# A change to a kernel

A Trainium2 kernel in raw Bass. Each change is traced through the code before it is run; then its result is given, and at the end why.

## The inputs

From the reference program:

~~~python
kernel_name = 'mk_audio_tower_d1_tok_audfeat512_r4_81dd2d'
~~~

The reference program's inputs, by name, type and shape:

~~~text
x: float32 [32, 125, 24]
L0_tok_W: float32 [128, 120]
L0_tok_b: float32 [128]
L0_tok_gamma: float32 [128]
L0_tok_beta: float32 [128]
L0_attn_Wq: float32 [128, 128]
L0_attn_bq: float32 [128]
L0_attn_Wk: float32 [128, 128]
L0_attn_bk: float32 [128]
L0_attn_Wv: float32 [128, 128]
L0_attn_bv: float32 [128]
L0_attn_Wo: float32 [128, 128]
L0_attn_bo: float32 [128]
L0_ffn_gate_w: float32 [16, 128]
L0_ffn_re_w1: float32 [16, 128, 512]
L0_ffn_re_b1: float32 [16, 512]
L0_ffn_re_w2: float32 [16, 512, 128]
L0_ffn_re_b2: float32 [16, 128]
L0_ffn_se_w1: float32 [2, 128, 512]
L0_ffn_se_b1: float32 [2, 512]
L0_ffn_se_w2: float32 [2, 512, 128]
L0_ffn_se_b2: float32 [2, 128]
~~~

## The kernel

This version passes the check below. Parts that the changes do not touch are left out, as marked.

~~~python
from contextlib import ExitStack
import concourse.bass as bass
from concourse import mybir
P = 128
F32 = mybir.dt.float32
ALU = mybir.AluOpType
ACT = mybir.ActivationFunctionType
# ... lines 8 to 15 stand in the diff
        out[name] = (at, at + width)
        at += width
    return out, at
def count(n, most):
    if isinstance(n, int):
        return None if n <= 0 else min(n, most)
    return n
def build(nc, xT, tok_w, columns, wide, rows, re_w1, re_w2, se_w1, se_w2, re_b2, se_b2, re_b1, out):
    D, B, T = xT.shape
    CTX = tok_w.shape[0] // D
    S = T - CTX + 1
    C = tok_w.shape[1]
    H, DH = 8, 16
    HP = 2 * DH
    G = H * HP // P
    E, _, F = re_w1.shape
    SH = se_w1.shape[0]
    EX = E + SH
    FB = F // P
    K = 4
    CB = 4
    NCH = B // CB
    CW = CB * S
    N = B * S
# ... lines 40 to 45 stand in the diff
    col_at, col_n = spans(COLUMNS)
    wide_at, wide_n = spans(WIDE)
    row_at, row_n = spans(ROWS)
    with ExitStack() as ctx:
        def sb(name, shape):
            return ctx.enter_context(nc.sbuf_tensor(name, shape, F32))
        def sem(name):
            return ctx.enter_context(nc.semaphore(name))
        cols_sb = sb("cols_sb", [P, col_n])
        wide_sb = sb("wide_sb", [P, wide_n])
        rows_sb = sb("rows_sb", [1, row_n])
        tokw_sb = sb("tokw_sb", [CTX * D, C])
        w_all = sb("w_all", [P, E, WE])
        w1_sb = sb("w1_sb", [P, SH, F])
        w2_sb = sb("w2_sb", [P, SH, FB, C])
        b2_sb = sb("b2_sb", [EX, C])
        xt_all = sb("xt_all", [P, B, S])
        store = sb("store", [P, B * C])
        hid_t = store[:, 0:B * S].rearrange("p (b s) -> p b s", b=B)
        x2_all = store[0:S, :].rearrange("p (b c) -> p b c", b=B)
        y_all = sb("y_all", [S, B, C])
# ... lines 67 to 82 left out
        w_t = sb("w_t", [P, 4, WE])
        w_flat = w_t[:, :, :].rearrange("p n w -> p (n w)")
        prob = w_flat[0:S, 0:16 * S].rearrange("s (p h n t) -> s p h n t", p=2, h=2, n=4)
        prob_t = w_flat[0:S, 16 * S:32 * S].rearrange("s (p h n t) -> s p h n t", p=2, h=2, n=4)
        hg_t = sb("hg_t", [P, 4, FB, TS])
        k_t = hg_t[:, :, :, :].rearrange("p n f t -> p (n f t)")[:, 0:4 * G * S].rearrange("p (n g s) -> p n g s", n=4, g=G)
        q_sb = sb("q_sb", [S, 2, H, DH])
        kden = sb("kden", [S, 2, H])
# ... lines 91 to 97 stand in the diff
        orec = sb("orec", [S, 2, H])
        onorm = sb("onorm", [S, 2, H, DH])
# ... lines 100 to 102 left out
        BE = B * E
        pick = w_flat[0:S, 0:K * BE].rearrange("s (k b e) -> s k b e", k=K, b=B)
        logits, left, hit = (w_flat[0:S, (K + n) * BE:(K + n + 1) * BE].rearrange("s (b e) -> s b e", b=B)
                             for n in range(3))
        h_flat = hg_t[:, :, :, :].rearrange("p n f t -> p (n f t)")
        chosen = h_flat[0:S, 0:BE].rearrange("s (b e) -> s b e", b=B)
        upto = h_flat[0:S, BE:3 * BE].rearrange("s (n b e) -> s n b e", n=2, b=B)
        top = sb("top", [S, K, B])
        first = sb("first", [S, B])
        zsum = sb("zsum", [S, B])
        zrec = sb("zrec", [S, B])
        gate_v = sb("gate_v", [S, K, B])
        comb = sb("comb", [S, B, EX])
# ... lines 116 to 122 stand in the diff
        tile_at = sb("tile_at", [S, E])
# ... lines 124 to 139 stand in the diff
        wqv = wide_sb[:, wide_at["wqv"][0]:wide_at["wqv"][1]]
        wo = wide_sb[:, wide_at["wo"][0]:wide_at["wo"][1]]
        gate_w = wide_sb[:, wide_at["gate"][0]:wide_at["gate"][1]]
        head_of = wide_sb[:, wide_at["head_of"][0]:wide_at["head_of"][1]].rearrange("p (g h) -> p g h", g=G)
        rank = wide_sb[0:S, wide_at["rank"][0]:wide_at["rank"][1]]
# ... lines 145 to 151 stand in the diff
        def column(name, n=0):
            at = col_at[name][0] + n
            return cols_sb[:, at:at + 1]
        ps = ctx.enter_context(nc.psum_tensor("ps", [P, 8, 512], F32))
# ... lines 156 to 159 left out
        w_in = sem("w_in")
# ... lines 161 to 218 left out
        x2t_kept = sem("x2t_kept")
        lg_psum = sem("lg_psum")
        lg_sb = sem("lg_sb")
# ... lines 222 to 224 left out
        cb_sb = sem("cb_sb")
        cbt_psum = sem("cbt_psum")
# ... lines 227 to 241 stand in the diff
        up_psum = sem("up_psum")
# ... lines 243 to 256 stand in the diff
                eng.wait_ge(s, n * per if per != 1 else n)
        def slots(eng, slot):
            lo = 4
            hi = B - 4
# ... lines 261 to 269 left out
        def pairs(eng, step, lag, lo):
            for i in range(lo):
                step(i, i % 2)
            with eng.Fori(lo, B - 1, 2) as i:
                for u in range(2):
# ... lines 275 to 290 stand in the diff
        @block.sync
        def _(sp):
            for i in range(CTX):
                sp.dma_start(xt_all[i * D:(i + 1) * D, :, :], xT[:, :, i:i + S]).then_inc(frames_in, 16)
            sp.dma_start(wide_sb[:, :], wide).then_inc(params_in, 16)
            sp.dma_start(rows_sb[:, :], rows).then_inc(params_in, 16)
            for e in range(0, E, 4):
                sp.dma_start(w_all[:, e:e + 4, 0:F], re_w1[e:e + 4].rearrange("e h f -> h e f")).then_inc(w_in, 16)
                for c in range(FB):
                    sp.dma_start(w_all[:, e:e + 4, F + FB + c * C:F + FB + (c + 1) * C],
                                 re_w2[e:e + 4, c * P:(c + 1) * P].rearrange("e p h -> p e h")).then_inc(w_in, 16)
            sp.dma_start(w_all[:, :, F:F + FB], re_b1).then_inc(w_in, 16)
            sp.dma_start(w1_sb[:, :, :], se_w1.rearrange("e h f -> h e f")).then_inc(w_in, 16)
            sp.dma_start(w2_sb[:, :, :, :].rearrange("p e c h -> p (e c) h"),
# ... lines 305 to 339 stand in the diff
        W_ALL = 16 * (E // 4 * (1 + FB) + 1 + 4)
        @block.gpsimd
        def _(pool):
            nc.gpsimd.memset(qpad[:, :, :, :], 0.0).then_inc(pads_zero, 1)
            nc.gpsimd.memset(v_pad[:, :, :, :], 0.0).then_inc(pads_zero, 1)
# ... lines 345 to 351 stand in the diff
            pairs(pool, keep_h2, 0, 0)
            def step(b, p):
                pool.wait_ge(x2_sb, b + 1)
                nc.gpsimd.tensor_copy(x2_all[:, b, :], x2[:, p, :]).then_inc(x2_kept, 1)
# ... lines 356 to 377 stand in the diff
            pe.wait_ge(tokw_in, 32)
            def tok_chunk(c, p):
# ... lines 380 to 388 left out
            def turn_y(b, p):
                pe.wait_ge(yt_sb, b + 1)
                after(pe, st_step, b - 1)
                nc.tensor.transpose(ps[0:S, 2 + p, 0:C], yt[:, p, :], ident).then_inc(y_psum, 1)
# ... lines 393 to 396 left out
            def slot(i, r):
# ... lines 398 to 478 left out
                if lives(i + 2):
# ... lines 480 to 482 left out
                    for g in range(G):
                        mm = nc.tensor.transpose(ps[:, M0, g * S:(g + 1) * S],
# ... lines 485 to 500 left out
            def gate_step(b, p):
# ... lines 502 to 505 left out
                if lives(b - 1):
                    pe.wait_ge(x2t_sb, b)
                    after(pe, lg_sb, b - 2)
# ... lines 509 to 519 stand in the diff
                    after(pe, cbt_sb, b - 1)
                    nc.tensor.transpose(ps[0:EX, 4 + p, 0:S], comb_b[:, p, :], ident_s).then_inc(cbt_psum, 1)
                if lives(b - 1):
                    pe.wait_ge(cbt_sb, b)
                    after(pe, b2_added, b - 2)
# ... lines 525 to 586 stand in the diff
            act.dma_start(cols_sb[:, :], columns).then_inc(tokw_in, 16)
            act.wait_ge(tokw_in, 32)
            with act.Fori(0, NCH - 1, 2) as c0:
                for u in range(2):
                    c = c0 + u
                    act.wait_ge(tok_psum, c + 1)
                    nc.scalar.activation(hid_t[:, bass.ts(c, CB), :].rearrange("p b s -> p (b s)"), ps[:, u, 0:CW],
                                         ACT.Relu, bias=column("tok_b")).then_inc(tok_sb, 1)
            act.wait_ge(bn_var, 1)
            nc.scalar.activation(bn_t[:, 1:2], bn_t[:, 0:1], ACT.Sqrt).then_inc(bn_std, 1)
            def keep_y(b, p):
                act.wait_ge(y_psum, b + 1)
                nc.scalar.copy(y_all[:, b, :], ps[0:S, 2 + p, 0:C]).then_inc(y_sb, 1)
# ... lines 600 to 605 left out
            def slot(i, r):
# ... lines 607 to 657 left out
            def keep_x2t(b, p):
                act.wait_ge(x2t_psum, b + 1)
                after(act, lg_psum, b - 1)
# ... lines 661 to 699 stand in the diff
            dve.wait_ge(tokw_in, 32)
            for c in range(NCH):
# ... lines 702 to 704 left out
            dve.wait_ge(tok_stats, NCH)
            v.bn_aggr(bn_mv[:, :], bn_st[:, :, :]).then_inc(bn_step, 1)
            dve.wait_ge(bn_step, 1)
            v.tensor_scalar(bn_t[:, 0:1], bn_mv[:, 1:2], BN_EPS, None, ALU.add).then_inc(bn_var, 1)
# ... lines 709 to 711 left out
            v.tensor_tensor(bn_t[:, 2:3], bn_t[:, 2:3], column("tok_gamma"), ALU.mult).then_inc(bn_step, 1)
            dve.wait_ge(bn_step, 3)
            v.scalar_tensor_tensor(bn_t[:, 3:4], bn_mv[:, 0:1], bn_t[:, 2:3], column("tok_beta"),
                                   ALU.mult, ALU.subtract).then_inc(bn_step, 1)
# ... lines 716 to 825 left out
            def gate_step(b, p):
                if lives(b):
                    after(dve, x2t_psum, b - 1)
                    after(dve, x2_kept, b - 1)
                    v.tensor_scalar(x2[:, p, :], y_all[:, b, :], mean2[:, bass.ds(b, 1)], rstd2[:, bass.ds(b, 1)],
                                    ALU.subtract, ALU.mult).then_inc(x2_sb, 1)
                if lives(b - 2):
                    dve.wait_ge(lg_psum, b - 1)
                    v.tensor_copy(logits[:, b - 2, :], ps[0:S, 2 + p, 0:E]).then_inc(lg_sb, 1)
            pairs(dve, gate_step, 2, 4)
            dve.wait_ge(lg_sb, B)
            steps = [0]
            def then(ins):
                steps[0] += 1
# ... lines 840 to 880 stand in the diff
                then(v.tensor_tensor(hit[:, :, :], left[:, :, :], top[:, k, :].unsqueeze(2).broadcast_to(wide3),
# ... lines 882 to 886 left out
                then(v.scalar_tensor_tensor(left[:, :, :], pick[:, k, :, :], -3.0e38, left[:, :, :],
                                            ALU.mult, ALU.add))
# ... lines 889 to 894 stand in the diff
                            ALU.subtract).then_inc(g_diff, 1)
# ... lines 896 to 901 left out
            v.tensor_tensor(gate_v[:, :, :], gate_v[:, :, :], first[:, :].unsqueeze(1).broadcast_to([S, K, B]),
                            ALU.subtract).then_inc(g_diff, 1)
# ... lines 904 to 908 left out
            for k in range(K):
                dst = comb[:, :, 0:E] if k == 0 else hit[:, :, :]
# ... lines 911 to 917 stand in the diff
                    v.tensor_copy(comb_b[:, p, :], comb[:, b, :]).then_inc(cb_sb, 1)
                if lives(b - 2):
                    d = b - 2
                    dve.wait_ge(b2_psum, d + 1)
# ... lines 922 to 969 stand in the diff
    from concourse import mybir as mb
    from concourse.bass_utils import run_bass_kernel_spmd
    a = {k: np.asarray(v) for k, v in inputs.items()}
    H, DH = 8, 16
    C = a["L0_tok_W"].shape[0]
    E, _, F = a["L0_ffn_re_w1"].shape
    B, T, D = a["x"].shape
    f32 = np.float32
    def padded_heads(w):
# ... lines 979 to 984 stand in the diff
    b1 = a["L0_ffn_se_b1"].reshape(-1, P).T
    re_b1 = a["L0_ffn_re_b1"].reshape(E, F // P, P).transpose(2, 0, 1)
    columns = np.concatenate([a["L0_tok_b"][:, None], a["L0_tok_gamma"][:, None], a["L0_tok_beta"][:, None],
                              padded_heads(a["L0_attn_bk"]).reshape(2, P).T, b1, a["L0_attn_bv"][:, None]], axis=1)
    wide = np.concatenate([padded_heads(a["L0_attn_Wk"].T), a["L0_attn_Wq"].T, a["L0_attn_Wv"].T, a["L0_attn_Wo"].T,
                           a["L0_ffn_gate_w"].T, np.eye(P, dtype=f32),
                           head_of.transpose(1, 0, 2).reshape(P, 2 * H),
# ... lines 992 to 1007 stand in the diff
~~~

## The check

Each version is built for the chip and then run in the instruction-level simulator with its race detector on. The run must end, and the outputs must be finite and agree with the reference within bounds. A version can fail by a data race, a semaphore race, a deadlock, NaN or inf, wrong values, a read of memory that it has not written, or a refusal by the build. The simulator fills memory that was never written with NaN and refuses most reads of bytes that still belong to an earlier tile. The race detector takes semaphore waits and drains, with what follows from them, as order. Queue order serves between TensorE's matmuls and transposes, except in the row-tile case below; on another engine it does not order a compute instruction's write after an earlier compute instruction's read, whatever the distance. It also counts as data races, when nothing orders them, two engines on one PSUM bank and 32-partition quadrant, reads included; two matmuls from different row tiles of one tiling mode into one bank and quadrant; and two Pool instructions in which different Q7 cores both read or both write the same 16 partitions, the cores being counted from each operand's start partition. A wait on an engine's compute instruction covers its earlier compute instructions. Most reads of SBUF or PSUM bytes last written under another tensor's name are refused, padding included.

## Change 1, to the kernel above

~~~diff
--- before.py
+++ after.py
@@ -8,8 +8,9 @@
 AX = mybir.AxisListType
 COLUMNS = [("tok_b", 1), ("tok_gamma", 1), ("tok_beta", 1), ("bk", 2), ("b1", 8), ("bv", 1)]
 WIDE = [("wk", 256), ("wqv", 256), ("wo", 128), ("gate", 16), ("ident", 128), ("head_of", 16), ("rank", 16),
-        ("before", 128), ("every", 128), ("before_e", 256), ("bq", 128)]
-ROWS = [("bo", 128), ("ones", 128), ("tile_no", 136)]
+        ("before", 128), ("every", 128), ("before_e", 256), ("bq", 128), ("numbers", 136), ("item_no", 128),
+        ("spare_no", 136)]
+ROWS = [("bo", 128), ("ones", 128)]
 def spans(groups):
     at, out = 0, {}
     for name, width in groups:
@@ -40,6 +41,8 @@
     TS = P
     NT = (K * N + E * (TS - 1)) // TS
     WE = F + FB + FB * C
+    U = 8
+    PRE = 4
     MAGIC = 12582912.0
     BN_EPS = LN_EPS = 1e-5
     ATT_EPS = 1e-6
@@ -91,7 +94,8 @@
         krec = sb("krec", [S, 2, H])
         qpad = sb("qpad", [S, 2, H, HP])
         q_t = sb("q_t", [P, 2, G, S])
-        v_pad = sb("v_pad", [S, 4, H, HP])
+        pad_v = sb("pad_v", [P, 4 * H * HP])
+        v_pad = pad_v[0:S, :].rearrange("s (n h d) -> s n h d", n=4, h=H)
         o_pad = sb("o_pad", [P, 2, G, S])
         bo_v = sb("bo_v", [1, C])
         smax = sb("smax", [S, 2, 2, 4])
@@ -116,7 +120,6 @@
         comb_b = sb("comb_b", [S, 2, EX])
         comb_t = sb("comb_t", [EX, 2, S])
         act_t = sb("act_t", [P, 2, FB, CW])
-        zeros = sb("zeros", [P, 4 * C])
         total = sb("total", [S, E])
         tiles_of = sb("tiles_of", [S, E])
         tile_pairs = sb("tile_pairs", [S, E, E])
@@ -124,16 +127,23 @@
         tile_end = sb("tile_end", [S, E])
         slot_at = sb("slot_at", [S, E])
         slot_f = sb("slot_f", [S, K, B])
-        slot_u = ctx.enter_context(nc.sbuf_tensor("slot_u", [S, K, B], mybir.dt.uint32))
+        slot_tile = sb("slot_tile", [S, K, B])
+        slot_row = sb("slot_row", [S, K, B])
         tile_e = sb("tile_e", [1, NT])
         tile_u = ctx.enter_context(nc.sbuf_tensor("tile_u", [1, NT], mybir.dt.int32))
-        xg = sb("xg", [P, 4, C])
+        item_of = sb("item_of", [P, NT])
+        token_of = sb("token_of", [P, NT])
+        item_u = ctx.enter_context(nc.sbuf_tensor("item_u", [P, NT], mybir.dt.uint32))
+        token_u = ctx.enter_context(nc.sbuf_tensor("token_u", [P, NT], mybir.dt.uint32))
+        row_hot = h_flat[0:S, 0:4 * TS].rearrange("s (n r) -> s n r", n=4)
+        tile_hot = h_flat[0:S, 4 * TS:4 * TS + 4 * NT].rearrange("s (n t) -> s n t", n=4)
+        xg = sb("xg", [P, U, C])
         xg_t = sb("xg_t", [P, 4, TS])
-        yg = sb("yg", [P, 4, C])
-        back = act_t[0:S, :, :, :].rearrange("s u f w -> s (u f w)")[:, 0:4 * K * C]\
-            .rearrange("s (n k c) -> s n k c", n=4, k=K)
-        slots_x = nc.dram_tensor("slots_x", [NT * TS, C], F32, kind="Internal").ap()
-        slots_y = nc.dram_tensor("slots_y", [NT * TS, C], F32, kind="Internal").ap()
+        yg = pad_v[:, 0:U * C].rearrange("p (n c) -> p n c", n=U)
+        shared = x2_all
+        back = w_flat[0:S, 0:8 * K * C].rearrange("s (n b k c) -> s n b k c", n=4, b=2, k=K)
+        tokens = nc.dram_tensor("tokens", [N, C], F32, kind="Internal").ap()
+        results = nc.dram_tensor("results", [1 + K * N + NT * TS, C], F32, kind="Internal").ap()
         ident = wide_sb[:, wide_at["ident"][0]:wide_at["ident"][1]]
         ident_s = ident[0:S, 0:S]
         wk = wide_sb[:, wide_at["wk"][0]:wide_at["wk"][1]].rearrange("p (g c) -> p g c", g=G)
@@ -145,7 +155,9 @@
         before = wide_sb[0:S, wide_at["before"][0]:wide_at["before"][0] + S]
         every = wide_sb[0:S, wide_at["every"][0]:wide_at["every"][0] + S]
         before_e = wide_sb[0:S, wide_at["before_e"][0]:wide_at["before_e"][1]].rearrange("p (e f) -> p e f", e=E)
-        tile_no = rows_sb[0:1, row_at["tile_no"][0]:row_at["tile_no"][1]]
+        numbers = wide_sb[:, wide_at["numbers"][0]:wide_at["numbers"][1]]
+        item_no = wide_sb[0:S, wide_at["item_no"][0]:wide_at["item_no"][1]]
+        spare_no = wide_sb[:, wide_at["spare_no"][0]:wide_at["spare_no"][1]]
         bq = wide_sb[0:S, wide_at["bq"][0]:wide_at["bq"][1]]
         bo = rows_sb[0:1, row_at["bo"][0]:row_at["bo"][1]]
         ones = rows_sb[0:1, row_at["ones"][0]:row_at["ones"][0] + S]
@@ -227,15 +239,15 @@
         cbt_sb = sem("cbt_sb")
         b2_psum = sem("b2_psum")
         b2_added = sem("b2_added")
-        zero_sb = sem("zero_sb")
-        zero_out = sem("zero_out")
         x2_kept = sem("x2_kept")
         chosen_ok = sem("chosen_ok")
         ranks_psum = sem("ranks_psum")
-        slots_ok = sem("slots_ok")
+        tokens_out = sem("tokens_out")
+        hot_sb = sem("hot_sb")
+        items_psum = sem("items_psum")
+        items_ok = sem("items_ok")
         tiles_ok = sem("tiles_ok")
-        scattered = sem("scattered")
-        xg_in = [sem(f"xg_in{n}") for n in range(4)]
+        xg_in = [sem(f"xg_in{n}") for n in range(U)]
         w_t_sb = sem("w_t_sb")
         xg_psum = sem("xg_psum")
         xg_sb = sem("xg_sb")
@@ -243,14 +255,15 @@
         up_sb = sem("up_sb")
         down_psum = sem("down_psum")
         yg_sb = sem("yg_sb")
-        yg_out = [sem(f"yg_out{n}") for n in range(4)]
+        yg_out = [sem(f"yg_out{n}") for n in range(U)]
         back_in = [sem(f"back_in{n}") for n in range(4)]
         part = sem("part")
+        routed_added = sem("routed_added")
         y_done = sem("y_done")
         f1_psum = sem("f1_psum")
         f1_sb = sem("f1_sb")
         f2_psum = sem("f2_psum")
-        f2_added = sem("f2_added")
+        shared_sb = sem("shared_sb")
         def after(eng, s, n, most=B, per=1):
             n = count(n, most)
             if n is not None:
@@ -275,16 +288,26 @@
                     step(i + u, u)
             for i in range(B, B + lag):
                 step(i, i % 2)
+        def items(eng, step):
+            for n in range(4):
+                step(n, n)
+            with eng.Fori(4, K * B - 4 - 3, 4) as n:
+                for u in range(4):
+                    step(n + u, u)
+            for n in range(K * B - 4, K * B):
+                step(n, n % 4)
         def slots_of_tiles(eng, slot):
-            lo = 4
-            hi = lo + (NT - 2 - lo) // 4 * 4
+            lo = U
+            hi = lo + (NT - 2 - lo) // U * U
             for i in range(-2, lo):
-                slot(i, i % 4)
-            with eng.Fori(lo, hi - 3, 4) as i:
-                for u in range(4):
+                slot(i, i % U)
+            with eng.Fori(lo, hi - (U - 1), U) as i:
+                for u in range(U):
                     slot(i + u, u)
             for i in range(hi, NT):
-                slot(i, i % 4)
+                slot(i, i % U)
+        def rounds(t, r, first):
+            return 16 * (t // U + first) if isinstance(t, int) else t * (16 // U) + (16 * first - 16 // U * r)
         def has(t):
             return not isinstance(t, int) or 0 <= t < NT
         block = ctx.enter_context(nc.Block())
@@ -305,35 +328,23 @@
                          se_w2.rearrange("e (c p) h -> p (e c) h", p=P)).then_inc(w_in, 16)
             sp.dma_start(b2_sb[0:E, :], re_b2).then_inc(w_in, 16)
             sp.dma_start(b2_sb[E:EX, :], se_b2).then_inc(w_in, 16)
-            sp.wait_ge(zero_sb, 1)
-            per = NT * TS * C // P
-            sp.dma_start(slots_x.rearrange("(p n) c -> p (n c)", p=P).rearrange("p (r w) -> p r w", w=4 * C),
-                         zeros[:, :].unsqueeze(1).broadcast_to([P, per // (4 * C), 4 * C])).then_inc(zero_out, 16)
-            sp.wait_ge(scattered, 16 * K * B)
-            def load(t, r):
-                after(sp, xg_psum, t - 3, NT)
-                sp.dma_start(xg[:, r, :], slots_x[bass.ts(t, TS), :]).then_inc(xg_in[r], 16)
-            def save(t, r):
-                sp.wait_ge(yg_sb, t + 1)
-                sp.dma_start(slots_y[bass.ts(t, TS), :], yg[:, r, :]).then_inc(yg_out[r], 16)
-            def slot(i, r):
-                if has(i + 4) or i < 0:
-                    if isinstance(i, int) and i == -2:
-                        for t in range(2):
-                            load(t, t)
-                    load(i + 4, r)
-                if has(i):
-                    save(i, r)
-            lo, hi = 4, 4 + (NT - 4 - 4) // 4 * 4
-            for i in range(-2, lo):
-                slot(i, i % 4)
-            with sp.Fori(lo, hi - 3, 4) as i:
+            with sp.Fori(0, NCH) as c:
+                sp.wait_ge(x2_kept, c * CB + CB)
+                sp.dma_start(tokens.rearrange("(b s) c -> s b c", s=S)[:, bass.ts(c, CB), :],
+                             x2_all[:, bass.ts(c, CB), :]).then_inc(tokens_out, 16)
+            for r in range(U):
+                sp.wait_ge(yg_out[r], 16 * ((NT - r + U - 1) // U))
+            items_y = results[1:1 + K * N, :].rearrange("(b s k) c -> s b k c", s=S, k=K)
+            def fetch(m, r):
+                after(sp, routed_added, 2 * m - 6)
+                sp.dma_start(back[:, r, :, :, :], items_y[:, bass.ds(2 * m, 2), :, :]).then_inc(back_in[r], 16)
+            for m in range(4):
+                fetch(m, m)
+            with sp.Fori(4, B // 2 - 3, 4) as m:
                 for u in range(4):
-                    slot(i + u, u)
-            for i in range(hi, NT):
-                slot(i, i % 4)
+                    fetch(m + u, u)
             with sp.Fori(0, NCH) as c:
-                sp.wait_ge(y_done, c * CB + CB)
+                sp.wait_ge(y_done, c + 1)
                 sp.dma_start(out.rearrange("b t c -> t b c")[:, bass.ts(c, CB), :],
                              y_all[:, bass.ts(c, CB), :]).then_inc(stored, 16)
             sp.wait_ge(stored, 16 * NCH)
@@ -345,7 +356,6 @@
             pool.wait_ge(pads_zero, 2)
             nc.gpsimd.memset(v_pad[:, :, :, DH:DH + 1], 1.0).then_inc(pads_zero, 1)
             nc.gpsimd.memset(comb[:, :, :], 1.0 / SH).then_inc(pads_zero, 1)
-            nc.gpsimd.memset(zeros[:, :], 0.0).then_inc(zero_sb, 1)
             def keep_h2(b, p):
                 pool.wait_ge(h2_sb, b + 1)
                 nc.gpsimd.tensor_copy(y_all[:, b, :], h2[:, p, :]).then_inc(h2_kept, 1)
@@ -356,22 +366,24 @@
                 pool.wait_ge(x2t_sb, b + 1)
                 nc.gpsimd.tensor_copy(xt_all[:, b, :], x2t[:, p, :]).then_inc(x2t_kept, 1)
             pairs(pool, step, 0, 0)
-            pool.wait_ge(x2_kept, B)
-            pool.wait_ge(zero_out, 16)
-            pool.wait_ge(slots_ok, 1)
-            for b in range(B):
-                for k in range(K):
-                    pool.indirect_dma_start(slots_x, bass.IndirectOffsetOnAxis(ap=slot_u[:, k, b:b + 1], axis=0),
-                                            x2_all[:, b, :], None).then_inc(scattered, 16)
-            for r in range(4):
-                pool.wait_ge(yg_out[r], 16 * ((NT - r + 3) // 4))
-            for b in range(B):
-                if b >= 4:
-                    pool.wait_ge(y_done, b - 3)
-                for k in range(K):
-                    pool.indirect_dma_start(back[:, b % 4, k, :], None, slots_y,
-                                            bass.IndirectOffsetOnAxis(ap=slot_u[:, k, b:b + 1], axis=0))\
-                        .then_inc(back_in[b % 4], 16)
+            pool.wait_ge(tokens_out, 16 * NCH)
+            pool.wait_ge(items_ok, 2)
+            def load(t):
+                if t >= U:
+                    pool.wait_ge(xg_psum, t - U + 1)
+                pool.indirect_dma_start(xg[:, t % U, :], None, tokens,
+                                        bass.IndirectOffsetOnAxis(ap=token_u[:, t:t + 1], axis=0))\
+                    .then_inc(xg_in[t % U], 16)
+            def save(t):
+                pool.wait_ge(yg_sb, t + 1)
+                pool.indirect_dma_start(results, bass.IndirectOffsetOnAxis(ap=item_u[:, t:t + 1], axis=0),
+                                        yg[:, t % U, :], None).then_inc(yg_out[t % U], 16)
+            for t in range(U):
+                load(t)
+            for t in range(NT):
+                save(t)
+                if t + U < NT:
+                    load(t + U)
         @block.tensor
         def _(pe):
             pe.wait_ge(frames_in, 16 * CTX)
@@ -509,11 +521,65 @@
                     nc.tensor.matmul(ps[0:S, 3 - p, 0:E], x2t[:, 1 - p, :], gate_w,
                                      start=True, stop=True).then_inc(lg_psum, 1)
             pairs(pe, gate_step, 1, 4)
+            pe.wait_ge(w_in, W_ALL)
+            pe.wait_ge(x2t_kept, B)
+            pe.wait_ge(lg_sb, B)
+            def chunk(c):
+                for e in range(SH):
+                    for fb in range(FB):
+                        after(pe, f1_sb, c * (SH * FB) + (e * FB + fb - FB + 1), 10 ** 6)
+                        nc.tensor.matmul(ps[:, fb, 0:CW], w1_sb[:, e, fb * P:(fb + 1) * P],
+                                         xt_all[:, bass.ts(c, CB), :], start=True, stop=True).then_inc(f1_psum, 1)
+                after(pe, shared_sb, c, 10 ** 6)
+                for s in range(CB):
+                    for e in range(SH):
+                        if s == 0:
+                            pe.wait_ge(f1_sb, c * (SH * FB) + (e + 1) * FB)
+                        for fb in range(FB):
+                            mm = nc.tensor.matmul(ps[0:S, 4, s * C:(s + 1) * C], act_t[:, e, fb, s * S:(s + 1) * S],
+                                                  w2_sb[:, e, fb, :], start=(e == 0 and fb == 0),
+                                                  stop=(e == SH - 1 and fb == FB - 1))
+                mm.then_inc(f2_psum, 1)
+            chunk(0)
+            chunk(1)
             pe.wait_ge(chosen_ok, 1)
             flat = chosen[:, :, :].rearrange("s b e -> s (b e)")
             nc.tensor.matmul(ps[0:S, 6, 0:B * E], before, flat, start=True, stop=True).then_inc(ranks_psum, 1)
             nc.tensor.matmul(ps[0:S, 7, 0:B * E], every, flat, start=True, stop=True).then_inc(ranks_psum, 1)
-            pe.wait_ge(w_in, W_ALL)
+            chunk(2)
+            def item_step(n, p):
+                pe.wait_ge(hot_sb, 2 * n + 2)
+                start = isinstance(n, int) and n == 0
+                stop = isinstance(n, int) and n == K * B - 1
+                nc.tensor.matmul(ps[:, 5, 0:NT], row_hot[:, p, :], tile_hot[:, p, :],
+                                 start=start, stop=stop).then_inc(items_psum, 1)
+            items(pe, item_step)
+            chunk(3)
+            def slot(i, r):
+                if has(i + 2):
+                    t, q = i + 2, (r + 2) % U
+                    pe.wait_ge(xg_in[q], rounds(t, q, 1))
+                    after(pe, xg_sb, t - 1, NT)
+                    nc.tensor.transpose(ps[:, q % 2, 0:TS], xg[:, q, :], ident).then_inc(xg_psum, 1)
+                if has(i + 1):
+                    t, q = i + 1, (r + 1) % U
+                    pe.wait_ge(xg_sb, t + 1)
+                    pe.wait_ge(w_t_sb, t + 1)
+                    after(pe, up_sb, (t - 1), NT)
+                    for fb in range(FB):
+                        mm = nc.tensor.matmul(ps[:, 2 + q % 2, fb * TS:(fb + 1) * TS], w_t[:, q % 4, fb * P:(fb + 1) * P],
+                                              xg_t[:, q % 4, :], start=True, stop=True)
+                    mm.then_inc(up_psum, 1)
+                if has(i):
+                    pe.wait_ge(up_sb, i + 1)
+                    after(pe, yg_sb, i - 1, NT)
+                    for fb in range(FB):
+                        at = F + FB + fb * C
+                        mm = nc.tensor.matmul(ps[:, 4 + r % 2, 0:C], hg_t[:, r % 4, fb, :], w_t[:, r % 4, at:at + C],
+                                              start=(fb == 0), stop=(fb == FB - 1))
+                    mm.then_inc(down_psum, 1)
+            slots_of_tiles(pe, slot)
+            pe.wait_ge(yg_sb, NT)
             def bias_step(b, p):
                 if lives(b):
                     pe.wait_ge(cb_sb, b + 1)
@@ -525,62 +591,8 @@
                     nc.tensor.matmul(ps[0:S, 7 - p, 0:C], comb_t[:, 1 - p, :], b2_sb[:, :],
                                      start=True, stop=True).then_inc(b2_psum, 1)
             pairs(pe, bias_step, 1, 4)
-            pe.wait_ge(x2t_kept, B)
-            pe.wait_ge(b2_added, B)
-            def up(c, e, n):
-                for fb in range(FB):
-                    if fb == 0:
-                        pass
-                    v = count(n * FB + fb + 1 - FB, 10 ** 6)
-                    if v is not None:
-                        pe.wait_ge(f1_sb, v)
-                    nc.tensor.matmul(ps[:, fb, 0:CW], w1_sb[:, e, fb * P:(fb + 1) * P],
-                                     xt_all[:, bass.ts(c, CB), :], start=True, stop=True).then_inc(f1_psum, 1)
-            def down(n, e):
-                pe.wait_ge(f1_sb, n * FB + FB)
-                v = count((n - 1) * CB, 10 ** 6)
-                if v is not None:
-                    pe.wait_ge(f2_added, v)
-                for s in range(CB):
-                    for fb in range(FB):
-                        mm = nc.tensor.matmul(ps[0:S, 4 + e % 2, s * C:(s + 1) * C],
-                                              act_t[:, e % 2, fb, s * S:(s + 1) * S], w2_sb[:, e, fb, :],
-                                              start=(fb == 0), stop=(fb == FB - 1))
-                    mm.then_inc(f2_psum, 1)
-            def chunk(c):
-                up(c, 0, c * SH)
-                for e in range(SH):
-                    if e + 1 < SH:
-                        up(c, e + 1, c * SH + e + 1)
-                    down(c * SH + e, e)
-            chunk(0)
-            with pe.Fori(1, NCH) as c:
+            for c in range(PRE, NCH):
                 chunk(c)
-            pe.wait_ge(f2_added, NCH * SH * CB)
-            def slot(i, r):
-                if has(i + 2):
-                    t, q = i + 2, (r + 2) % 4
-                    pe.wait_ge(xg_in[q], 16 * (t // 4 + 1) if isinstance(t, int) else t * 4 + (16 - 4 * q))
-                    after(pe, xg_sb, t - 1, NT)
-                    nc.tensor.transpose(ps[:, q % 2, 0:TS], xg[:, q, :], ident).then_inc(xg_psum, 1)
-                if has(i + 1):
-                    t, q = i + 1, (r + 1) % 4
-                    pe.wait_ge(xg_sb, t + 1)
-                    pe.wait_ge(w_t_sb, t + 1)
-                    after(pe, up_sb, (t - 1), NT)
-                    for fb in range(FB):
-                        mm = nc.tensor.matmul(ps[:, 2 + q % 2, fb * TS:(fb + 1) * TS], w_t[:, q, fb * P:(fb + 1) * P],
-                                              xg_t[:, q, :], start=True, stop=True)
-                    mm.then_inc(up_psum, 1)
-                if has(i):
-                    pe.wait_ge(up_sb, i + 1)
-                    after(pe, yg_sb, i - 1, NT)
-                    for fb in range(FB):
-                        at = F + FB + fb * C
-                        mm = nc.tensor.matmul(ps[:, 4 + r % 2, 0:C], hg_t[:, r, fb, :], w_t[:, r, at:at + C],
-                                              start=(fb == 0), stop=(fb == FB - 1))
-                    mm.then_inc(down_psum, 1)
-            slots_of_tiles(pe, slot)
         @block.scalar
         def _(act):
             act.dma_start(tokw_sb[:, :], tok_w).then_inc(tokw_in, 16)
@@ -661,39 +673,41 @@
                 after(act, x2t_kept, b - 1)
                 nc.scalar.copy(x2t[:, p, :], ps[:, p, 0:S]).then_inc(x2t_sb, 1)
             pairs(act, keep_x2t, 0, 2)
+            def chunk(c):
+                for e in range(SH):
+                    after(act, f2_psum, c, 10 ** 6)
+                    for fb in range(FB):
+                        act.wait_ge(f1_psum, c * (SH * FB) + (e * FB + fb + 1))
+                        nc.scalar.activation(act_t[:, e, fb, :], ps[:, fb, 0:CW], ACT.Gelu,
+                                             bias=column("b1", e * FB + fb)).then_inc(f1_sb, 1)
+                act.wait_ge(f2_psum, c + 1)
+                nc.scalar.activation(shared[:, c * CB:(c + 1) * CB, :].rearrange("s b c -> s (b c)"),
+                                     ps[0:S, 4, 0:CB * C], ACT.Copy, scale=1.0 / SH).then_inc(shared_sb, 1)
+            act.wait_ge(tokens_out, 16 * NCH)
+            for c in range(PRE):
+                chunk(c)
             act.wait_ge(g_diff, 2)
             nc.scalar.activation(left[:, :, :], left[:, :, :], ACT.Exp).then_inc(g_exp, 1)
             nc.scalar.activation(gate_v[:, :, :], gate_v[:, :, :], ACT.Exp).then_inc(g_exp, 1)
             act.wait_ge(g_diff, 3)
             nc.scalar.activation(gate_v[:, :, :], gate_v[:, :, :], ACT.Exp).then_inc(g_exp, 1)
+            def slot(i, r):
+                if has(i + 1):
+                    t, q = i + 1, (r + 1) % U
+                    act.wait_ge(up_psum, t + 1)
+                    after(act, down_psum, t - 3, NT)
+                    for fb in range(FB):
+                        g = nc.scalar.activation(hg_t[:, q % 4, fb, :], ps[:, 2 + q % 2, fb * TS:(fb + 1) * TS], ACT.Gelu,
+                                                 bias=w_t[:, q % 4, F + fb:F + fb + 1])
+                    g.then_inc(up_sb, 1)
+            slots_of_tiles(act, slot)
             def keep_comb_t(b, p):
                 act.wait_ge(cbt_psum, b + 1)
                 after(act, b2_psum, b - 1)
                 nc.scalar.copy(comb_t[:, p, :], ps[0:EX, 4 + p, 0:S]).then_inc(cbt_sb, 1)
             pairs(act, keep_comb_t, 0, 2)
-            def chunk(c):
-                for e in range(SH):
-                    n = c * SH + e
-                    v = count((n - 1) * CB, 10 ** 6)
-                    if v is not None:
-                        act.wait_ge(f2_psum, v)
-                    for fb in range(FB):
-                        act.wait_ge(f1_psum, n * FB + fb + 1)
-                        nc.scalar.activation(act_t[:, e % 2, fb, :], ps[:, fb, 0:CW], ACT.Gelu,
-                                             bias=column("b1", e * FB + fb)).then_inc(f1_sb, 1)
-            chunk(0)
-            with act.Fori(1, NCH) as c:
+            for c in range(PRE, NCH):
                 chunk(c)
-            def slot(i, r):
-                if has(i + 1):
-                    t, q = i + 1, (r + 1) % 4
-                    act.wait_ge(up_psum, t + 1)
-                    after(act, down_psum, t - 3, NT)
-                    for fb in range(FB):
-                        g = nc.scalar.activation(hg_t[:, q, fb, :], ps[:, 2 + q % 2, fb * TS:(fb + 1) * TS], ACT.Gelu,
-                                                 bias=w_t[:, q, F + fb:F + fb + 1])
-                    g.then_inc(up_sb, 1)
-            slots_of_tiles(act, slot)
         @block.vector
         def _(dve):
             v = nc.vector
@@ -840,41 +854,6 @@
                 ins.then_inc(gstep, 1)
                 dve.wait_ge(gstep, steps[0])
             wide3 = [S, B, E]
-            def slots_of_tokens():
-                dve.wait_ge(ranks_psum, 2)
-                cnt = ps[0:S, 7, 0:B * E].rearrange("s (b e) -> s b e", e=E)
-                rank_in = ps[0:S, 6, 0:B * E].rearrange("s (b e) -> s b e", e=E)
-                then(v.tensor_copy(upto[:, 0, :, :], cnt))
-                a, d = 0, 1
-                while d < B:
-                    then(v.tensor_tensor(upto[:, 1 - a, d:B, :], upto[:, a, d:B, :], upto[:, a, 0:B - d, :], ALU.add))
-                    then(v.tensor_copy(upto[:, 1 - a, 0:d, :], upto[:, a, 0:d, :]))
-                    a, d = 1 - a, 2 * d
-                then(v.tensor_scalar(total[:, :], upto[:, a, B - 1, :], 1.0 / TS, (TS - 1) / (2.0 * TS),
-                                     ALU.mult, ALU.add))
-                then(v.tensor_scalar(total[:, :], total[:, :], MAGIC, None, ALU.add))
-                then(v.tensor_scalar(tiles_of[:, :], total[:, :], MAGIC, None, ALU.subtract))
-                then(v.tensor_tensor(tile_pairs[:, :, :], before_e, tiles_of[:, :].unsqueeze(1).broadcast_to([S, E, E]),
-                                     ALU.mult))
-                then(v.tensor_reduce(tile_at[:, :], tile_pairs[:, :, :], AX.X, ALU.add))
-                then(v.tensor_tensor(tile_end[:, :], tile_at[:, :], tiles_of[:, :], ALU.add))
-                then(v.tensor_scalar(slot_at[:, :], tile_at[:, :], float(TS), None, ALU.mult))
-                o = 1 - a
-                then(v.tensor_tensor(upto[:, o, :, :], upto[:, a, :, :], cnt, ALU.subtract))
-                then(v.tensor_tensor(upto[:, o, :, :], upto[:, o, :, :], rank_in, ALU.add))
-                then(v.tensor_tensor(upto[:, o, :, :], upto[:, o, :, :],
-                                     slot_at[:, :].unsqueeze(1).broadcast_to([S, B, E]), ALU.add))
-                for k in range(K):
-                    then(v.tensor_tensor(hit[:, :, :], pick[:, k, :, :], upto[:, o, :, :], ALU.mult))
-                    then(v.tensor_reduce(slot_f[:, k, :], hit[:, :, :], AX.X, ALU.add))
-                v.tensor_copy(slot_u[:, :, :], slot_f[:, :, :]).then_inc(slots_ok, 1)
-                ended = act_t[0:1, :, :, :].rearrange("o u f w -> o (u f w)")[:, 0:NT * E]\
-                    .rearrange("o (t e) -> o t e", e=E)
-                then(v.tensor_tensor(ended, tile_end[0:1, :].unsqueeze(1).broadcast_to([1, NT, E]),
-                                     tile_no.unsqueeze(2).broadcast_to([1, NT, E]), ALU.is_le))
-                then(v.tensor_reduce(tile_e[:, :], ended, AX.X, ALU.add))
-                v.tensor_scalar(tile_u[:, :], tile_e[:, :], float(E - 1), None, ALU.min).then_inc(tiles_ok, 1)
-                dve.wait_ge(tiles_ok, 1)
             then(v.tensor_copy(left[:, :, :], logits[:, :, :]))
             for k in range(K):
                 then(v.tensor_reduce(top[:, k, :], left[:, :, :], AX.X, ALU.max))
@@ -889,6 +868,62 @@
             then(v.tensor_tensor(chosen[:, :, :], pick[:, 0, :, :], pick[:, 1, :, :], ALU.add))
             then(v.tensor_tensor(chosen[:, :, :], chosen[:, :, :], pick[:, 2, :, :], ALU.add))
             v.tensor_tensor(chosen[:, :, :], chosen[:, :, :], pick[:, 3, :, :], ALU.add).then_inc(chosen_ok, 1)
+            dve.wait_ge(ranks_psum, 2)
+            cnt = ps[0:S, 7, 0:B * E].rearrange("s (b e) -> s b e", e=E)
+            rank_in = ps[0:S, 6, 0:B * E].rearrange("s (b e) -> s b e", e=E)
+            then(v.tensor_copy(upto[:, 0, :, :], cnt))
+            a, d = 0, 1
+            while d < B:
+                then(v.tensor_tensor(upto[:, 1 - a, d:B, :], upto[:, a, d:B, :], upto[:, a, 0:B - d, :], ALU.add))
+                then(v.tensor_copy(upto[:, 1 - a, 0:d, :], upto[:, a, 0:d, :]))
+                a, d = 1 - a, 2 * d
+            then(v.tensor_scalar(total[:, :], upto[:, a, B - 1, :], 1.0 / TS, (TS - 1) / (2.0 * TS),
+                                 ALU.mult, ALU.add))
+            then(v.tensor_scalar(total[:, :], total[:, :], MAGIC, None, ALU.add))
+            then(v.tensor_scalar(tiles_of[:, :], total[:, :], MAGIC, None, ALU.subtract))
+            then(v.tensor_tensor(tile_pairs[:, :, :], before_e, tiles_of[:, :].unsqueeze(1).broadcast_to([S, E, E]),
+                                 ALU.mult))
+            then(v.tensor_reduce(tile_at[:, :], tile_pairs[:, :, :], AX.X, ALU.add))
+            then(v.tensor_tensor(tile_end[:, :], tile_at[:, :], tiles_of[:, :], ALU.add))
+            then(v.tensor_scalar(slot_at[:, :], tile_at[:, :], float(TS), None, ALU.mult))
+            o = 1 - a
+            then(v.tensor_tensor(upto[:, o, :, :], upto[:, a, :, :], cnt, ALU.subtract))
+            then(v.tensor_tensor(upto[:, o, :, :], upto[:, o, :, :], rank_in, ALU.add))
+            then(v.tensor_tensor(upto[:, o, :, :], upto[:, o, :, :],
+                                 slot_at[:, :].unsqueeze(1).broadcast_to([S, B, E]), ALU.add))
+            for k in range(K):
+                then(v.tensor_tensor(hit[:, :, :], pick[:, k, :, :], upto[:, o, :, :], ALU.mult))
+                then(v.tensor_reduce(slot_f[:, k, :], hit[:, :, :], AX.X, ALU.add))
+            then(v.tensor_scalar(slot_tile[:, :, :], slot_f[:, :, :], 1.0 / TS, -(TS - 1) / (2.0 * TS),
+                                 ALU.mult, ALU.add))
+            then(v.tensor_scalar(slot_tile[:, :, :], slot_tile[:, :, :], MAGIC, None, ALU.add))
+            then(v.tensor_scalar(slot_tile[:, :, :], slot_tile[:, :, :], MAGIC, None, ALU.subtract))
+            then(v.scalar_tensor_tensor(slot_row[:, :, :], slot_tile[:, :, :], -float(TS), slot_f[:, :, :],
+                                        ALU.mult, ALU.add))
+            row_at_n = slot_row[:, :, :].rearrange("s k b -> s (k b)")
+            tile_at_n = slot_tile[:, :, :].rearrange("s k b -> s (k b)")
+            def item_step(n, p):
+                after(dve, items_psum, n - 3, K * B)
+                v.tensor_scalar(row_hot[:, p, :], numbers[0:S, 0:TS], row_at_n[:, bass.ds(n, 1)], None,
+                                ALU.is_equal).then_inc(hot_sb, 1)
+                v.tensor_scalar(tile_hot[:, p, :], numbers[0:S, 0:NT], tile_at_n[:, bass.ds(n, 1)],
+                                item_no[:, bass.ds(n, 1)], ALU.is_equal, ALU.mult).then_inc(hot_sb, 1)
+            items(dve, item_step)
+            dve.wait_ge(items_psum, K * B)
+            found = ps[:, 5, 0:NT]
+            then(v.scalar_tensor_tensor(item_of[:, :], found, 0.0, spare_no, ALU.is_equal, ALU.mult))
+            then(v.tensor_scalar(token_of[:, :], found, 1.0 / K, -(K + 1) / (2.0 * K), ALU.mult, ALU.add))
+            then(v.tensor_tensor(item_of[:, :], item_of[:, :], found, ALU.add))
+            then(v.tensor_scalar(token_of[:, :], token_of[:, :], MAGIC, None, ALU.add))
+            then(v.tensor_scalar(token_of[:, :], token_of[:, :], MAGIC, 0.0, ALU.subtract, ALU.max))
+            v.tensor_copy(token_u[:, :], token_of[:, :]).then_inc(items_ok, 1)
+            v.tensor_copy(item_u[:, :], item_of[:, :]).then_inc(items_ok, 1)
+            ended = h_flat[0:1, 0:NT * (E - 1)].rearrange("o (t e) -> o t e", t=NT)
+            then(v.tensor_tensor(ended, tile_end[0:1, 0:E - 1].unsqueeze(1).broadcast_to([1, NT, E - 1]),
+                                 numbers[0:1, 0:NT].unsqueeze(2).broadcast_to([1, NT, E - 1]), ALU.is_le))
+            then(v.tensor_reduce(tile_e[:, :], ended, AX.X, ALU.add))
+            v.tensor_copy(tile_u[:, :], tile_e[:, :]).then_inc(tiles_ok, 1)
+            dve.wait_ge(tiles_ok, 1)
             v.tensor_tensor(left[:, :, :], logits[:, :, :], top[:, 0, :].unsqueeze(2).broadcast_to(wide3),
                             ALU.subtract).then_inc(g_diff, 1)
             v.tensor_tensor(gate_v[:, :, :], top[:, :, :], top[:, 0, :].unsqueeze(1).broadcast_to([S, K, B]),
@@ -911,7 +946,21 @@
                 then(v.tensor_tensor(dst, pick[:, k, :, :], gate_v[:, k, :].unsqueeze(2).broadcast_to(wide3), ALU.mult))
                 if k:
                     then(v.tensor_tensor(comb[:, :, 0:E], comb[:, :, 0:E], hit[:, :, :], ALU.add))
-            slots_of_tokens()
+            def slot(i, r):
+                if has(i + 2):
+                    t, q = i + 2, (r + 2) % U
+                    e = dve.value_load(tile_u[0:1, bass.ds(t, 1)], min_val=0, max_val=E - 1)
+                    after(dve, down_psum, t - 3, NT)
+                    v.tensor_copy(w_t[:, q % 4, :], w_all[:, e, :]).then_inc(w_t_sb, 1)
+                    dve.wait_ge(xg_psum, t + 1)
+                    after(dve, up_psum, t - 3, NT)
+                    v.tensor_copy(xg_t[:, q % 4, :], ps[:, q % 2, 0:TS]).then_inc(xg_sb, 1)
+                if has(i):
+                    dve.wait_ge(down_psum, i + 1)
+                    if not (isinstance(i, int) and i < U):
+                        dve.wait_ge(yg_out[r], rounds(i, r, 0))
+                    v.tensor_copy(yg[:, r, :], ps[:, 4 + r % 2, 0:C]).then_inc(yg_sb, 1)
+            slots_of_tiles(dve, slot)
             def bias_step(b, p):
                 if lives(b):
                     after(dve, cbt_psum, b - 1)
@@ -922,48 +971,25 @@
                     v.tensor_tensor(y_all[:, d, :], ps[0:S, 6 + p, 0:C], y_all[:, d, :], ALU.add).then_inc(b2_added, 1)
             pairs(dve, bias_step, 2, 4)
             dve.wait_ge(b2_added, B)
-            def chunk(c):
-                for e in range(SH):
-                    n = c * SH + e
-                    dve.wait_ge(f2_psum, n * CB + CB)
-                    if e:
-                        dve.wait_ge(f2_added, n * CB)
-                    for s in range(CB):
-                        b = c * CB + s
-                        v.scalar_tensor_tensor(y_all[:, b, :], ps[0:S, 4 + e % 2, s * C:(s + 1) * C],
-                                               1.0 / SH, y_all[:, b, :],
-                                               ALU.mult, ALU.add).then_inc(f2_added, 1)
-            chunk(0)
-            with dve.Fori(1, NCH) as c:
-                chunk(c)
-            def slot(i, r):
-                if has(i + 2):
-                    t, q = i + 2, (r + 2) % 4
-                    e = dve.value_load(tile_u[0:1, bass.ds(t, 1)], min_val=0, max_val=E - 1)
-                    after(dve, down_psum, t - 3, NT)
-                    v.tensor_copy(w_t[:, q, :], w_all[:, e, :]).then_inc(w_t_sb, 1)
-                    dve.wait_ge(xg_psum, t + 1)
-                    after(dve, up_psum, t - 3, NT)
-                    v.tensor_copy(xg_t[:, q, :], ps[:, q % 2, 0:TS]).then_inc(xg_sb, 1)
-                if has(i):
-                    dve.wait_ge(down_psum, i + 1)
-                    if not (isinstance(i, int) and i < 4):
-                        dve.wait_ge(yg_out[r], 16 * (i // 4) if isinstance(i, int) else i * 4 - 4 * r)
-                    v.tensor_copy(yg[:, r, :], ps[:, 4 + r % 2, 0:C]).then_inc(yg_sb, 1)
-            slots_of_tiles(dve, slot)
-            def combine(b, r):
-                dve.wait_ge(back_in[r], 16 * b + (64 - 16 * r))
+            def combine(b, r, half):
                 for k in range(K):
-                    ins = v.scalar_tensor_tensor(y_all[:, b, :], back[:, r, k, :], gate_v[:, k, bass.ds(b, 1)],
+                    ins = v.scalar_tensor_tensor(y_all[:, b, :], back[:, r, half, k, :], gate_v[:, k, bass.ds(b, 1)],
                                                  y_all[:, b, :], ALU.mult, ALU.add)
                     if k < K - 1:
                         ins.then_inc(part, 1)
                         dve.wait_ge(part, b * (K - 1) + (k + 1))
                     else:
-                        ins.then_inc(y_done, 1)
-            with dve.Fori(0, B - 3, 4) as b:
-                for u in range(4):
-                    combine(b + u, u)
+                        ins.then_inc(routed_added, 1)
+            with dve.Fori(0, B - 7, 8) as b:
+                for u in range(8):
+                    if u % 2 == 0:
+                        dve.wait_ge(back_in[u // 2], b * 2 + 16)
+                    combine(b + u, u // 2, u % 2)
+            dve.wait_ge(routed_added, B)
+            for c in range(NCH):
+                dve.wait_ge(shared_sb, c + 1)
+                seqs = slice(c * CB, (c + 1) * CB)
+                v.tensor_tensor(y_all[:, seqs, :], y_all[:, seqs, :], shared[:, seqs, :], ALU.add).then_inc(y_done, 1)
 def kernel(**inputs):
     import numpy as np
     import concourse.bacc as bacc
@@ -979,6 +1005,11 @@
         o = np.zeros(w.shape[:-1] + (H, 2 * DH), f32)
         o[..., :DH] = w.reshape(w.shape[:-1] + (H, DH))
         return o.reshape(w.shape[:-1] + (2 * H * DH,))
+    S, K = T - a["L0_tok_W"].shape[1] // D + 1, 4
+    NT = (K * B * S + E * (P - 1)) // P
+    item_no = np.zeros((P, K, B), f32)
+    item_no[0:S] = 1 + (np.arange(B)[None, None, :] * S + np.arange(S)[:, None, None]) * K + np.arange(K)[None, :, None]
+    item_no = item_no.reshape(P, K * B)
     head_of = np.zeros((2, P, H), f32)
     for h in range(H):
         head_of[h // 4, 32 * (h % 4):32 * (h % 4) + DH, h] = 1.0
@@ -992,16 +1023,17 @@
                            np.broadcast_to(np.arange(E, 0, -1, dtype=f32), (P, E)),
                            np.triu(np.ones((P, P), f32), 1), np.ones((P, P), f32),
                            np.broadcast_to(np.tril(np.ones((E, E), f32), -1).reshape(1, -1), (P, E * E)),
-                           np.broadcast_to(a["L0_attn_bq"], (P, C))], axis=1)
-    rows = np.concatenate([a["L0_attn_bo"], np.ones(P, f32),
-                           np.arange(136, dtype=f32)])[None, :]
+                           np.broadcast_to(a["L0_attn_bq"], (P, C)),
+                           np.broadcast_to(np.arange(NT, dtype=f32), (P, NT)), item_no,
+                           1 + K * B * S + P * np.arange(NT, dtype=f32)[None, :] + np.arange(P, dtype=f32)[:, None]],
+                          axis=1)
+    rows = np.concatenate([a["L0_attn_bo"], np.ones(P, f32)])[None, :]
     arrays = {"xT": a["x"].transpose(2, 0, 1), "tok_w": a["L0_tok_W"].T, "columns": columns, "wide": wide,
               "rows": rows, "re_w1": a["L0_ffn_re_w1"], "re_w2": a["L0_ffn_re_w2"], "se_w1": a["L0_ffn_se_w1"],
               "se_w2": a["L0_ffn_se_w2"], "re_b2": a["L0_ffn_re_b2"], "se_b2": a["L0_ffn_se_b2"], "re_b1": re_b1}
     arrays = {k: np.ascontiguousarray(v) for k, v in arrays.items()}
     nc = bacc.Bacc("TRN2", target_bir_lowering=False, num_devices=1)
     args = [nc.dram_tensor(k, v.shape, mb.dt.from_np(v.dtype), kind="ExternalInput").ap() for k, v in arrays.items()]
-    S = T - a["L0_tok_W"].shape[1] // D + 1
     args.append(nc.dram_tensor("y", (B, S, C), mb.dt.float32, kind="ExternalOutput").ap())
     build(nc, *args)
     return run_bass_kernel_spmd(nc, [arrays], core_ids=[0]).results[0]["y"]
~~~

### Trace

1. Hunks in order.
   - COLUMNS/WIDE/ROWS: `numbers`, `item_no`, `spare_no` join `wide_sb`; `tile_no` leaves `rows_sb`.
   - Constants: `U = 8`, `PRE = 4`.
   - `v_pad` becomes a view of `pad_v` [P, 1024]; `zeros` and `slot_u` go.
   - New `slot_tile`, `slot_row`, `item_of`, `token_of`, `item_u`, `token_u`. `row_hot`/`tile_hot` lie over `hg_t`, `yg` over `pad_v`, `shared` over `x2_all`, `back` over `w_t`. DRAM gets `tokens` and `results`.
   - Semaphores: `tokens_out`, `hot_sb`, `items_psum`, `items_ok`, `routed_added`, `shared_sb`; `xg_in` and `yg_out` have 8 each.
   - Helpers: `items`, `slots_of_tiles` by 8, `rounds`.
   - Sync stores tokens, then fetches `back`. Pool gathers and scatters by tile.
   - PE, ACT and DVE: shared chunks 0 to 3 come early, tiles next, then bias, then chunks 4 to 7.
   - The inverse index is computed by one-hot matmuls. The host builds the new constants.

2. Sizes. `item_no` is 128 = K*B, so B = 32 and NCH = 8. `gate` gives E = 16, and `numbers` needs NT = 136, which fits S = 121: (15488 + 2032)//128 = 136. `b1` has 8 columns = SH*FB. `upto` ends at 3*512 = 1536 inside `h_flat` of 4*FB*128, which rules out FB = 2; FB = 4, SH = 2 fits. Then `act_t[:, e, ...]` with extent 2 is in bounds, WE = 1028, and `w_flat` has 4112 columns against 4096 for `back`. `row_hot` and `tile_hot` end at 512 + 544 = 1056; `ended` needs 136*15 = 2040 of 2048; `yg` needs 1024 of 1024. All fit.

3. SBUF growth: xg +2048, four index arrays +2176, wide +1600, slot_tile and slot_row +1024; against zeros -2048, yg -2048, rows -544, slot_u -512. Net is about +1.7 KiB per partition. Visible tensors come to roughly 198000 bytes of about 212992, but lines 67 to 82 are left out, so the total cannot be formed. A small risk stays open.

4. Host constants. `item_no` is [S,K,B] flattened k-major, matching `"s k b -> s (k b)"` on `slot_row`. Its value is 1+(b*S+s)*K+k. `spare_no` is 1+15488+128t+p, at most 32896, and `results` has 1+15488+17408 = 32897 rows. In bounds.

5. Does rounding hold? `slot_tile`: slot 127 gives 0.992-0.496 = 0.496, rounds to 0; slot 128 gives 0.504, rounds to 1. `token_of`: item 1 gives -0.375 to 0, item 4 gives 0.375 to 0, item 5 gives 0.625 to 1; empty (0) gives -1, and `ALU.max` lifts it to 0. The spacing of floats at MAGIC is 1, and each MAGIC add is stored before the subtract. Correct.

6. One-hot loop: n = 0..3, Fori(4,121,4) covers 4..123, then 124..127. DVE slot n%4 waits `items_psum` n-3: n = 4 waits 1, so matmul 0 has read it. PE waits `hot_sb` 2n+2, after both writes. `start` only at n = 0 clears bank 5, and no other printed matmul in this stretch touches bank 5 (chunks use 0 to 4, ranks 6 and 7), so the accumulation is kept. Overwriting `chosen` is safe after `dve.wait_ge(ranks_psum, 2)`; `upto` reads end under `then`. `found` is read after `items_psum` 128, and each two-input instruction has only one PSUM operand. PE writes bank 5 again at tile 1, behind `w_t_sb`, which follows these reads.

7. Chunk banks. Up number n = 8c+4e+fb waits `f1_sb` n-3, so n-4 in that bank has been read. Initially `x2t_kept` B covers banks 0 and 1, `lg_sb` B covers 2 and 3. Down: four groups in bank 4 run one after another, so each `start` clears only bits of finished groups. `f2_psum` counts one per chunk; ACT waits c before rewriting `act_t`, and PE waits `shared_sb` c before rewriting bank 4. The earlier users of bank 4 sit in left-out lines.

8. Could the early chunks deadlock? ACT runs chunks 0 to 3 before the exps. PE's chunk 2 waits on `chosen_ok` and chunk 3 on the items; DVE produces both before its first need of `g_exp`. ACT's `tokens_out` needs only Pool copies and sync. No cycle.

9. Does `shared` overwrite live x2? ACT waits `tokens_out, 16 * NCH`, the full total, so all token DMAs have read `x2_all`. The DMA skill page says only the full increment means landed; both waiters use the total, and Pool's gathers follow it as well. The indirect DMAs that read `x2_all` are gone.

10. Tiles. hi = 8+126//8*8 = 128; Fori(8,121,8) covers 8..127, and 128..135 follow. i = -2 gives r = 6, q = 0. `rounds`: t = 10, q = 2, first = 1 gives 20+12 = 32 = 16*2; t = 16, q = 0 gives 48. For `yg`, t = 9, r = 1 gives 16. Depth-4 buffers use q%4 with the old `t - 3` waits; bank parity is kept since 8 is even. `load(8)` waits `xg_psum` 1, and `load(t+8)` follows `save(t)`, while slot i needs tile i+2 only, loaded after save(i-6). No stall.

11. Bank handover into the tiles: PE waited for all `f1_sb` of chunk 3 before its last downs, so banks 0 to 3 are free. The first down in bank 4 waits `up_sb` 1, an ACT instruction after its copy from bank 4. Writes to `hg_t` follow `up_psum`, which needs a DVE copy later than `ended`. `w_t` over `pick` follows waited DVE instructions; the exps' waits are in lines left out.

12. Scatter: indices in one DMA are unique, since each item occurs once and spare rows differ by slot. That meets the skill's unique-index rule. Every row 1..15488 is written; row 0 is not read. Unwritten rows of `pad_v` beyond S are filled by DVE before the scatter.

13. `back`: sync waits each `yg_out[r]` for 16*17, so all 136 tiles have been saved and `w_t` is dead. `fetch(4)` waits `routed_added` 2, which frees slot 0 (b = 0, 1). Combine waits 2b+16: b = 8 gives 32, the second fetch. Fori b = 0, 8, 16, 24 covers 32. The source row (b,s,k) agrees with the item number.

14. Tail: PE's `yg_sb, NT` frees banks before bias. Bias ends with `cbt_sb` 32 awaited, so bank 4 is free for chunk 4. DVE waits `routed_added, B` and `shared_sb` c+1, then counts `y_done` per chunk; sync waits c+1. Removed semaphores have no printed waiter left.

15. Step 10 omits `ended` dropping the last expert: a tile past every end gets 15 at most, so the old `min` is not needed for `value_load`.

16. No fault was found. The riskiest new access is `shared` over `x2_all`, closed by `act.wait_ge(tokens_out, 16 * NCH)`; the remaining doubt is SBUF space and unseen lines. The forecast is a pass.

Verdict before the run: it passes the check (chance of passing: 83 in 100).

### Result

The version passed the check.

## Why change 1 passed

A near version failed with a data race:

~~~text
PsumBankConflict: PSUM bank conflict (core 0): PE WRITE(ps) and the earlier DVE READ(ps) both use PSUM bank 2, partitions 0-31, and nothing orders them: the earlier instruction is DVE instruction #732 and engine PE is only synchronized with DVE instructions through #731.
Prior Instruction I-4991 : DVE TensorCopy wait:S[lg_psum]>=31 out=[dt.float32@w_t_set+2528:[[4112, 121], [1, 16]]] in=[dt.float32@ps_set+1024:[[4096, 121], [1, 16]]]  update:S[lg_sb]++1
[cut]
~~~

From that version to this one:

~~~diff
--- before.py
+++ after.py
@@ -524,4 +524,5 @@
             pe.wait_ge(w_in, W_ALL)
             pe.wait_ge(x2t_kept, B)
+            pe.wait_ge(lg_sb, B)
             def chunk(c):
                 for e in range(SH):
@@ -579,4 +580,5 @@
                     mm.then_inc(down_psum, 1)
             slots_of_tiles(pe, slot)
+            pe.wait_ge(yg_sb, NT)
             def bias_step(b, p):
                 if lives(b):
~~~

The place most easily broken is the handover of PSUM banks when the shared chunks move up, directly behind `pairs(pe, gate_step, 1, 4)`. In the gate loop DVE still copies logits out of `ps[0:S, 2 + p, 0:E]`, banks 2 and 3, while the first chunk has PE write `ps[:, fb, 0:CW]`, banks 0 to 3. The first four up-projections wait on no `f1_sb`, so only the lines before `def chunk(c)` can order them.

`pe.wait_ge(x2t_kept, B)` covers banks 0 and 1 only: Pool copies x2t after ACT has read those banks. `pe.wait_ge(lg_sb, B)` covers the logits copies.

The near version lacks that wait. Its message names the DVE TensorCopy into the logits, waiting `lg_psum` >= 31 and incrementing `lg_sb`, as the unordered read of bank 2; the PE write is likely the chunk's matmul with `fb` = 2. PE's last `lg_sb` wait inside the gate loop lags behind, hence "only synchronized with DVE instructions through #731".

The rule comes from the message and the PSUM page: two engines on one bank and quadrant need an order. The second added wait, `pe.wait_ge(yg_sb, NT)`, guards the entry to the bias loop; the message does not reach it.

On a chip. No chip run of this version is shown, and a pass in the simulator leaves that open.

The trace in hindsight. The forecast was right. Step 7 decided it: "`lg_sb` B covers 2 and 3" is the very wait the near version lacked. Step 14 also named the other added wait, `yg_sb, NT`. Step 1 is wrong about DVE: it prints no early shared chunks there, and DVE adds all eight chunks of `shared` last, as step 14 has it. Step 3's 198000 is low: the printed tensors sum to about 201800 bytes, still below the limit of about 212,800. Step 3 left the SBUF total open because tensors are left out; the pass settles that it fits. Step 7 left earlier users of bank 4 and step 11 the exps' waits to unprinted lines; the passing run reports no race in either.

To carry over. When a block of matmuls is moved to follow a different loop, check for each PSUM bank it writes first that TensorE waits for the last reader of that bank in the new predecessor, since a wait inside that loop can lag behind its final reads.
